# A change to a kernel

A Trainium2 kernel in raw Bass. Each change is traced through the code before it is run; then its result is given, and at the end why.

## The inputs

From the reference program:

~~~python
kernel_name = 'mk_decoder_preln_d1_seqx_r4_682b52'
~~~

The reference program's inputs, by name, type and shape:

~~~text
x: float32 [8, 512, 256]
ctx_1024: float32 [8, 64, 256]
mask_BxSxS2_if1: int32 [8, 512, 64]
L0_attn_w_qkv: float32 [768, 256]
L0_attn_w_out: float32 [256, 256]
L0_xattn_Wq: float32 [256, 256]
L0_xattn_bq: float32 [256]
L0_xattn_Wk: float32 [256, 256]
L0_xattn_bk: float32 [256]
L0_xattn_Wv: float32 [256, 256]
L0_xattn_bv: float32 [256]
L0_xattn_Wo: float32 [256, 256]
L0_xattn_bo: float32 [256]
L0_ffn_Wqkv: float32 [768, 256]
L0_ffn_bqkv: float32 [768]
L0_ffn_Wo: float32 [256, 256]
L0_ffn_bo: float32 [256]
L0_ffn_g1: float32 [256]
L0_ffn_be1: float32 [256]
L0_ffn_g2: float32 [256]
L0_ffn_be2: float32 [256]
L0_ffn_Wg: float32 [8, 256]
L0_ffn_W1: float32 [8, 256, 1024]
L0_ffn_b1: float32 [8, 1024]
L0_ffn_W2: float32 [8, 1024, 256]
L0_ffn_b2: float32 [8, 256]
~~~

## The kernel

This version passes the check below. Parts that the changes do not touch are left out, as marked.

~~~python
from contextlib import ExitStack
import concourse.bass as bass
from concourse import mybir
F32 = mybir.dt.float32
BF16 = mybir.dt.bfloat16
I32 = mybir.dt.int32
U32 = mybir.dt.uint32
ALU = mybir.AluOpType
ACT = mybir.ActivationFunctionType
AX = mybir.AxisListType
P = 128
B, S, D = 8, 512, 256
KD = D // P
TILES = S // P
HEADS, HD = 16, 16
WINDOW, PREFIX = 128, 16
CTX = 64
# ... lines 18 to 23 stand in the diff
QK_SCALE = HD ** -0.5
GROUP = 4
GROUPS = HEADS // GROUP
HEAD_COLS = 3 * 256 + 128
GROUP_COLS = GROUP * HEAD_COLS + 256
NEG = -(2.0 ** 30)
# ... lines 30 to 32 left out
        self.sem = ctx.enter_context(nc.semaphore(name))
        self.per, self.ahead = per, ahead
    def count(self, n, k):
        return n * self.per + (k + self.ahead)
def group_heads(g):
    return [8 * (g // 2) + 2 * j + g % 2 for j in range(GROUP)]
def wait_apart(eng, passed, sem, value):
    eng.wait_ge(sem, value)
    eng.sem_inc(passed.sem, 1)
# ... lines 42 to 47 left out
def layernorm_rstd(nc, pool, moments, veps, eps, half, rstd, sig_moments, sig_veps, sig_rstd, n):
    pool.wait_ge(sig_moments.sem, sig_moments.count(n, TILES))
    nc.gpsimd.tensor_tensor(veps[:, :], moments[:, :, 1], eps, ALU.add).then_inc(sig_veps.sem, 1)
    pool.wait_ge(sig_veps.sem, sig_veps.count(n, 1))
    nc.gpsimd.tensor_tensor(rstd[:, :], veps[:, :], half, ALU.pow).then_inc(sig_rstd.sem, 1)
def layernorm_apply(nc, dve, x, out, moments, rstd, sig_rstd, sig_done, n):
    dve.wait_ge(sig_rstd.sem, sig_rstd.count(n, 1))
    for c in range(TILES):
        nc.vector.tensor_scalar(out[:, c, :], x[:, c, :], moments[:, c, 0:1], rstd[:, c:c + 1],
# ... lines 57 to 63 stand in the diff
CROSS_SUMS, WINDOW_SUMS = KD, GROUPS
def attention_program(nc, t, mem, later_loads):
    ctx = ExitStack()
    with ctx:
        def sb(name, shape, dt=F32):
            return ctx.enter_context(nc.sbuf_tensor(name, shape, dt))
        def signal(name, per, ahead=0):
            return Signal(ctx, nc, name, per, ahead)
        def cross_signal(name, per, ahead=0):
            return Signal(ctx, nc, name, per, ahead - per)
        identf = sb("identf", [P, P])
# ... lines 75 to 82 stand in the diff
        ctx_rows = sb("ctx_rows", [P, D])
        head_rows = sb("head_rows", [P, 8])
        w_qkv = sb("w_qkv", [P, KD, 3 * D])
        w_out = sb("w_out", [P, KD, D])
# ... lines 87 to 90 left out
        b_q2 = sb("b_q2", [P, KD])
        b_q2s = sb("b_q2s", [P, KD])
# ... lines 93 to 107 left out
        xn = sb("xn", [P, TILES, D])
        xn2 = sb("xn2", [P, TILES, D])
        xT = sb("xT", [P, KD, S])
# ... lines 111 to 118 stand in the diff
        top_prefix = sb("top_prefix", [P, 2, HEADS])
        top2 = sb("top2", [P, TILES, HEADS])
        shift = sb("shift", [P, TILES, P], BF16)
        shiftT = sb("shiftT", [P, S], BF16)
        shift2 = sb("shift2", [P, TILES, P], BF16)
        shiftT2 = sb("shiftT2", [P, S], BF16)
        probs = sb("probs", [P, 2, GROUP_COLS])
        rden = sb("rden", [P, S])
        oT = sb("oT", [P, KD, S])
        oT2 = sb("oT2", [P, KD, S])
# ... lines 129 to 133 left out
        ctxT = sb("ctxT", [P, KD, 2, CTX])
        k2 = sb("k2", [P, KD, 8, CTX])
        v2 = sb("v2", [P, D])
        v2pair = sb("v2pair", [P, D])
        q2T = sb("q2T", [P, KD, S])
        x2 = sb("x2", [P, TILES, D])
        ps_max = mem["ps_a"]
# ... lines 141 to 146 stand in the diff
        x_loaded = signal("x_loaded", 16)
        xres_loaded = signal("xres_loaded", 16)
        ctx_loaded = signal("ctx_loaded", 32)
# ... lines 150 to 155 left out
        ln2_stats = cross_signal("ln2_stats", TILES)
        ln2_moments = cross_signal("ln2_moments", TILES)
        ln2_veps = cross_signal("ln2_veps", 1)
        ln2_rstd = cross_signal("ln2_rstd", 1)
        ln2_done = cross_signal("ln2_done", TILES)
        work_full = signal("work_full", len(FILLS), -len(CROSS_FILLS))
        xT_ready = signal("xT_ready", KD)
        xT2_ready = cross_signal("xT2_ready", KD)
# ... lines 164 to 172 left out
        max_full = signal("max_full", CROSS_MAX + WINDOW_MAX, -CROSS_MAX)
        max_free = signal("max_free", CROSS_MAX + WINDOW_MAX, 2 - CROSS_MAX)
        top_joined = signal("top_joined", 1)
# ... lines 176 to 181 stand in the diff
        exp_full = signal("exp_full", CROSS_EXP + WINDOW_EXP, -CROSS_EXP)
        exp_done = signal("exp_done", CROSS_EXP + WINDOW_EXP, 2 - CROSS_EXP)
        probs_used = signal("probs_used", CROSS_SUMS + WINDOW_SUMS, 2 - CROSS_SUMS)
        out_recip = signal("out_recip", 2 * KD, -KD)
        out_free = signal("out_free", 2 * KD, 1 - KD)
        ctxT_ready = signal("ctxT_ready", 1)
        k2_ready = signal("k2_ready", 2)
        v2_biased = signal("v2_biased", 1)
        v2_ready = signal("v2_ready", 1)
        mask_ready = cross_signal("mask_ready", 1)
# ... lines 192 to 198 stand in the diff
        sp_passed = signal("waits_passed_sync", 0)
        def released(n, name):
            kind, k = name.rstrip("01"), int(name[-1]) if name[-1] in "01" else 0
            sig, count = {
                "xT": (xT_ready, k + 1), "q": (part_rest, k + 1), "k": (part_rest, k + 3), "v": (v_ready, 2 * k + 2),
                "vg": (vprefix_ready, 2), "shiftT": (shiftT_ready, 1), "ctxT": (ctxT_ready, 1), "k2": (k2_ready, 2),
                "v2": (v2_biased, 1), "out": (x1_ready, k + 1), "xT2_": (xT2_ready, k + 1), "q2_": (q2_ready, k + 1),
                "shiftT2": (shiftT2_ready, 1), "out2_": (x2_ready, k + 1),
            }[kind]
            return sig.sem, sig.count(n, count)
        def work_place(n, name):
            if isinstance(n, int) and n == 0:
                j = WINDOW_FILLS.index(name)
                return WINDOW_FILLS, j, j % 2
            order = CROSS_FILLS if isinstance(n, int) and n == B else FILLS
# ... lines 214 to 226 left out
        with nc.Block() as block:
            @block.sync
            def _(sp):
                n_const = 0
                def const(dst, src):
                    nonlocal n_const
                    sp.dma_start(dst, src).then_inc(consts_loaded.sem, 16)
                    n_const += 1
# ... lines 235 to 248 stand in the diff
                const(ctx_rows[:, :], t["c_ctx_rows"])
                const(head_rows[:, :], t["c_head_rows"])
                for dst, src in ((w_out, "w_outT"), (w_q2, "w_q2T"), (w_k2, "w_k2T"), (w_v2, "w_v2T"), (w_o2, "w_o2T")):
                    const(dst[:, :, :], t[src].rearrange("(k p) n -> p k n", p=P))
                const(b_q2[:, :], t["b_q2"])
                const(b_k2[:, :], t["b_k2"])
                const(b_v2[:, :], t["b_v2"].partition_broadcast(P))
                const(b_o2[:, :], t["b_o2"].partition_broadcast(P))
                assert n_const == N_CONST
                def split_side(n, side, stored):
                    for tile in range(KD):
                        for part, sig in enumerate((part_hi, part_mid, part_lo)):
                            sp.wait_ge(sig.sem, sig.count(n, KD * side + tile + 1))
                            sp.dma_start(t["qk_parts"][side, part, tile * P:(tile + 1) * P, :],
                                         parts[:, part, KD * side + tile, :]).then_inc(stored.sem, 16)
                    sp.wait_ge(stored.sem, stored.count(n, 16 * 6))
                    dst, order = ((q_rows, Q_PARTS), (k_rows, K_PARTS))[side]
                    for block_, part in enumerate(order):
                        sp.dma_start(dst[block_ * HD:(block_ + 1) * HD, :, :],
                                     t["qk_parts"][side, part].rearrange("(h r) s -> r h s", r=HD)
# ... lines 269 to 271 left out
                def iteration(n, last):
                    first = isinstance(n, int) and n == 0
                    if not first:
                        sp.wait_ge(ctxT_ready.sem, ctxT_ready.count(n, 0))
# ... lines 276 to 284 left out
                    if not first:
                        sp.wait_ge(x1_ready.sem, x1_ready.count(n, 2))
                    sp.dma_start(x_res[:, :, :], tiles_of(t["x"][n])).then_inc(xres_loaded.sem, 16)
# ... lines 288 to 293 stand in the diff
                    sp.wait_ge(x2_ready.sem, x2_ready.count(n, 2))
                    sp.dma_start(tiles_of(t["x2"][n - 1]), x2[:, :, :]).then_inc(x2_stored.sem, 16)
                iteration(0, False)
# ... lines 297 to 305 left out
            def _(pool):
                nc.gpsimd.memset(half[:, :], -0.5).then_inc(consts_set.sem, 1)
                nc.gpsimd.memset(eps[:, :], EPS).then_inc(consts_set.sem, 1)
# ... lines 309 to 318 stand in the diff
                        nc.gpsimd.tensor_tensor(parts[:, 2, j, :], rest[:, j, :], parts[:, 1, j, :],
                                                ALU.subtract).then_inc(part_lo.sem, 1)
                def ln_first(m):
                    layernorm_rstd(nc, pool, moments, veps, eps[:, :], half[:, :], rstd, ln_moments, ln_veps, ln_rstd, m)
                def iteration(n, window=True, cross=True, last=False):
                    if window:
                        low_parts(n, (0, 1))
                    if cross:
                        layernorm_rstd(nc, pool, moments2, veps2, eps[:, :], half[:, :], rstd2, ln2_moments, ln2_veps, ln2_rstd, n)
                    if window:
                        low_parts(n, (2, 3))
                    if cross:
                        nc.gpsimd.tensor_tensor(x1b[:, :, :], x1[:, :, :],
                                                b_o2[:, :].unsqueeze(1).broadcast_to([P, TILES, D]),
                                                ALU.add).then_inc(x1b_ready.sem, 1)
                    if window and not last:
# ... lines 335 to 340 stand in the diff
                iteration(B - 1, last=True)
                iteration(B, window=False)
            @block.vector
            def _(dve):
# ... lines 345 to 348 left out
                def split_rest(n, tiles):
                    for j in tiles:
                        ps = work_take(dve, n, ("q0", "q1", "k0", "k1")[j])
                        dve.wait_ge(part_hi.sem, part_hi.count(n, j + 1))
                        nc.vector.scalar_tensor_tensor(rest[:, j, :], ps, QK_SCALE if j < 2 else 1.0, parts[:, 0, j, :],
                                                       ALU.mult, ALU.subtract).then_inc(part_rest.sem, 1)
                def prefix_values(n):
                    ps = work_take(dve, n, "vg")
                    for odd in range(2):
                        nc.vector.tensor_tensor(v_prefix[:, odd, :], ps[:, 0:D], prefix_rows[:, odd, :],
                                                ALU.mult).then_inc(vprefix_ready.sem, 1)
# ... lines 360 to 378 left out
                def shift_parts(n, tops, out, hi, ready):
                    nc.vector.tensor_scalar(out[:, :, 0:HEADS], tops[:, :, :], -1.0, None,
                                            ALU.mult).then_inc(hi.sem, 1)
# ... lines 382 to 385 left out
                def normalise(n, k, out):
# ... lines 387 to 390 left out
                    nc.vector.tensor_tensor(out[:, k % KD, :], ps_out[:, 0, :], rden[:, :],
                                            ALU.mult).then_inc(out_free.sem, 1)
                def residual(n, names, base, out, sig):
                    for i, name in enumerate(names):
                        ps = work_take(dve, n, name)
                        nc.vector.tensor_tensor(out[:, 2 * i:2 * i + 2, :], ps.rearrange("p (c d) -> p c d", c=2),
                                                base[:, 2 * i:2 * i + 2, :], ALU.add).then_inc(sig.sem, 1)
                def context_keys(n):
                    ps = work_take(dve, n, "k2")
                    for tile in range(KD):
                        nc.vector.scalar_tensor_tensor(
                            k2[:, tile, :, :], ps[:, tile * CTX:(tile + 1) * CTX].unsqueeze(1).broadcast_to([P, 8, CTX]),
                            b_k2[:, tile:tile + 1], head_rows[:, :].unsqueeze(2).broadcast_to([P, 8, CTX]),
                            ALU.add, ALU.mult).then_inc(k2_ready.sem, 1)
                    ps = work_take(dve, n, "v2")
                    nc.vector.tensor_tensor(v2[:, :], ps[:, 0:D], b_v2[:, :], ALU.add).then_inc(v2_biased.sem, 1)
                    dve.wait_ge(v2_biased.sem, v2_biased.count(n, 1))
                    nc.vector.tensor_tensor(v2pair[:, :], v2[:, :], ctx_rows[:, :], ALU.mult).then_inc(v2_ready.sem, 1)
                def iteration(n, window=True, cross=True, last=False):
                    if window:
                        split_rest(n, (0, 1))
                    if cross:
# ... lines 413 to 415 left out
                        layernorm_statistics(nc, dve, x1, stats2, moments2, passed, ln2_stats, ln2_moments, n)
                    if window:
                        split_rest(n, (2, 3))
# ... lines 419 to 424 stand in the diff
                        nc.vector.tensor_scalar(mask_add[:, :, :, :],
                                                mask_in[:, :, :].unsqueeze(2).broadcast_to([P, TILES, 2, CTX]), 0, NEG_MASK,
                                                ALU.is_equal, ALU.mult).then_inc(mask_ready.sem, 1)
# ... lines 428 to 430 left out
                    if window:
# ... lines 432 to 436 left out
                        shift_parts(n, top, shift, shift_hi, shift_ready)
                    if cross:
                        for tile in range(KD):
# ... lines 440 to 453 stand in the diff
                dve.sem_inc(x2_stored.sem, 16)
                ln_first(0)
                iteration(0, cross=False)
# ... lines 457 to 459 left out
                iteration(B, window=False)
            @block.scalar
            def _(act):
                def copy_out(n, name, sig, pieces):
                    ps = work_take(act, n, name)
                    for out, src in pieces(ps):
                        nc.scalar.activation(out, src, ACT.Copy).then_inc(sig.sem, 1)
                def high_parts(n, tiles):
                    for j in tiles:
                        ps = work_take(act, n, ("q0", "q1", "k0", "k1")[j])
                        nc.scalar.activation(parts[:, 0, j, :], ps, ACT.Copy,
                                             scale=QK_SCALE if j < 2 else 1.0).then_inc(part_hi.sem, 1)
# ... lines 472 to 474 left out
                def shift_rows(n, name, out, sig):
                    ps = work_take(act, n, name)
                    nc.scalar.activation(out[:, :], ps.bitcast(BF16)[:, 0:S], ACT.Copy).then_inc(sig.sem, 1)
# ... lines 478 to 483 left out
                def iteration(n, window=True, cross=True):
                    if window:
                        for k in range(KD):
                            copy_out(n, f"xT{k}", xT_ready, lambda ps: [(xT[:, k, :], ps)])
                        high_parts(n, (0, 1))
                        high_parts(n, (2, 3))
                        for i in range(2):
                            copy_out(n, f"v{i}", v_ready, lambda ps: [
# ... lines 492 to 494 left out
                    if cross:
                        for k in range(KD):
                            copy_out(n, f"xT2_{k}", xT2_ready, lambda ps: [(xT2[:, k, :], ps)])
                        for tile in range(KD):
                            ps = work_take(act, n, f"q2_{tile}")
                            nc.scalar.activation(q2T[:, tile, :], ps, ACT.Identity, scale=QK_SCALE,
                                                 bias=b_q2s[:, tile:tile + 1]).then_inc(q2_ready.sem, 1)
                        shift_rows(n, "shiftT2", shiftT2, shiftT2_ready)
                        for tile in range(KD):
# ... lines 504 to 519 stand in the diff
            @block.tensor
            def _(pe):
                def features(n):
                    for k in range(KD):
                        ps = work_claim(pe, n, f"xT{k}")
                        pe.wait_ge(ln_done.sem, ln_done.count(n, TILES))
                        for c in range(TILES):
                            mm = nc.tensor.transpose(ps[:, c * P:(c + 1) * P], xn[:, c, k * P:(k + 1) * P], identf[:, :])
                        mm.then_inc(work_full.sem, 1)
                def queries_or_keys(n, tiles):
                    pe.wait_ge(xT_ready.sem, xT_ready.count(n, KD))
                    for j in tiles:
                        ps = work_claim(pe, n, ("q0", "q1", "k0", "k1")[j])
                        for k in range(KD):
                            mm = nc.tensor.matmul(ps, w_qkv[:, k, j * P:(j + 1) * P], xT[:, k, :],
                                                  start=(k == 0), stop=(k == KD - 1))
                        mm.then_inc(work_full.sem, 1)
                def values(n):
# ... lines 538 to 546 left out
                    for r in range(GROUP):
                        for k in range(KD):
                            mm = nc.tensor.matmul(ps[32 * r:32 * r + 32, 0:D], xT[:, k, 0:32], w_qkv[:, k, 2 * D:3 * D],
# ... lines 550 to 554 left out
                def window_scores(n, f):
                    if f < 4:
                        c, j, heads, width, mask = 0, f, 4, P, mask_qk[:, 1, P:2 * P]
                    else:
                        c = 1 if f < 12 else 2 + (f - 12) // 9
                        j = f - 4 if f < 12 else (f - 12) % 9
                        heads, width, mask = 2, 2 * P, mask_qk[:, min(c, 2) - 1, :]
                    q0 = c * P
                    ps = max_claim(n, CROSS_MAX + f)
                    if j < HEADS // heads:
                        nc.tensor.matmul(ps.rearrange("p (h k) -> p h k", h=heads), ident[:, :],
                                         mask.unsqueeze(1).broadcast_to([P, heads, width]),
# ... lines 567 to 579 stand in the diff
                    ps = work_claim(pe, n, name)
                    pe.wait_ge(ready.sem, ready.count(n, 1))
                    for c in range(TILES):
                        mm = nc.tensor.transpose(ps.bitcast(BF16)[:, c * P:(c + 1) * P], src[:, c, :], ident[:, :])
# ... lines 584 to 587 left out
                def window_shifted(n, g):
                    def add(ps, col, lhsT, rhs):
                        width = rhs.shape[-1]
                        return nc.tensor.matmul(ps[:, col:col + width], lhsT, rhs, start=False, stop=True,
                                                skip_group_check=True)
                    f = CROSS_EXP + 9 * g
                    for h in group_heads(g):
                        for tiles, lo, width in (((0, 1), 0, 512), ((2, 3), 256, 384)):
                            ps = exp_claim(n, f)
                            nc.tensor.matmul(ps[:, 0:width], ident[:, :], mask_kq[:, lo:lo + width] if lo == 0 else mask_kq[:, 256:640],
# ... lines 598 to 609 stand in the diff
                                              start=False, stop=True, skip_group_check=True)
                    mm.then_inc(exp_full.sem, 1)
                def out_claim(n, k):
                    pe.wait_ge(out_free.sem, out_free.count(n, k))
                def window_values(n, g):
# ... lines 615 to 622 left out
                    for kt in range(TILES + 1):
                        for side in range(2):
                            for j in range(GROUP):
                                w = slice(32 * (4 * tile + j), 32 * (4 * tile + j) + 32)
                                if kt < TILES:
                                    q0, q1 = kt * P, min(kt + 2, TILES) * P
                                    lhsT = v_half[:, odd, kt, w] if side == 0 else half_cols[:, odd, :]
                                    rhs = pr[:, HEAD_COLS * j + 256 * kt:HEAD_COLS * j + 256 * kt + q1 - q0]
                                else:
                                    q0, q1 = 256, 512
# ... lines 633 to 647 left out
                def context_features(n):
                    ps = work_claim(pe, n, "ctxT")
                    pe.wait_ge(ctx_loaded.sem, ctx_loaded.count(n, 32))
                    for k in range(KD):
                        mm = nc.tensor.transpose(ps[:, k * P:(k + 1) * P], ctx_in[:, k * P:(k + 1) * P], identf[:, :])
                    mm.then_inc(work_full.sem, 1)
                def context_kv(n):
                    ps = work_claim(pe, n, "k2")
                    pe.wait_ge(ctxT_ready.sem, ctxT_ready.count(n, 1))
                    for tile in range(KD):
                        for k in range(KD):
                            mm = nc.tensor.matmul(ps[:, tile * CTX:(tile + 1) * CTX], w_k2[:, k, tile * P:(tile + 1) * P],
                                                  ctxT[:, k, 0, :], start=(tile == 0 and k == 0), stop=(k == KD - 1),
                                                  skip_group_check=True)
                    mm.then_inc(work_full.sem, 1)
                    ps = work_claim(pe, n, "v2")
                    for k in range(KD):
                        mm = nc.tensor.matmul(ps[:, 0:D], ctxT[:, k, :, :].rearrange("p r c -> p (r c)"), w_v2[:, k, :],
                                              start=(k == 0), stop=(k == KD - 1))
                    mm.then_inc(work_full.sem, 1)
# ... lines 668 to 719 left out
                def iteration(n, window=True, cross=True):
                    if window:
                        features(n)
                        queries_or_keys(n, (0, 1))
                    if cross:
                        output(n, ("out0", "out1"), oT, w_out, 0)
                    if window:
                        queries_or_keys(n, (2, 3))
                        values(n)
                    if cross:
                        context_queries(n)
# ... lines 731 to 736 stand in the diff
                    if cross:
                        shift_transposes(n, "shiftT2", shift2, shift2_ready)
                    for i in range(PAIRS):
                        if cross:
                            context_shifted(n, i)
                        if window:
                            for f in range(ahead + 3 * i, ahead + 3 * i + 3):
                                window_scores(n, f)
                    if cross:
# ... lines 746 to 752 stand in the diff
                    if window:
                        window_shifted(n, 1)
                        window_values(n, 0)
# ... lines 756 to 775 stand in the diff
NO_TOKEN = float(1 << 20)
E, DF = 8, 1024
KF = DF // P
MH, MD = 4, 64
M_SCALE = MD ** -0.5
POS = 16
NGROUPS = S // (TILES * POS)
STEPS = B * S // P + E
TABLE = STEPS + 2
ROUTE_FILLS = ["out0", "out1", "yT0", "yT1", "logits", "ranks", "totals"]
MIX_FILLS = ["xT0", "xT1", "q0", "q1", "out0", "out1", "k0", "k1", "v0", "v1", "yT0", "yT1", "logits",
             "shiftT", "ranks", "totals"]
MIX_WORK = [f for f in MIX_FILLS if f not in ROUTE_FILLS]
def mixing_constants(ctx, nc, t):
    shapes = {
        "identf": ([P, P], F32, "c_identity"), "ident": ([P, P], BF16, "c_identity16"),
        "mask_pos": ([P, P], BF16, "c_mask_pos"),
        "sel_head": ([P, MH, P], BF16, "c_sel_head"),
# ... lines 794 to 816 left out
def mixing_program(nc, t, mem, consts, keep):
    ctx = ExitStack()
    with ctx:
        def sb(name, shape, dt=F32):
            return ctx.enter_context(nc.sbuf_tensor(name, shape, dt))
        def signal(name, per, ahead=0):
            return Signal(ctx, nc, name, per, ahead)
# ... lines 824 to 848 left out
        shift = sb("m_shift", [P, TILES, P], BF16)
        shiftT = sb("m_shiftT", [P, S], BF16)
# ... lines 851 to 882 left out
        consts_set = signal("m_consts_set", 0)
# ... lines 884 to 906 left out
        shiftT_ready = signal("m_shiftT_ready", 1)
# ... lines 908 to 960 left out
        with nc.Block() as block:
            @block.sync
            def _(sp):
# ... lines 964 to 988 left out
                sp.wait_ge(consts_set.sem, 9)
# ... lines 990 to 1002 left out
            def _(pool):
                nc.gpsimd.memset(half[:, :], -0.5).then_inc(consts_set.sem, 1)
                nc.gpsimd.memset(eps[:, :], EPS).then_inc(consts_set.sem, 1)
                nc.gpsimd.memset(shift[:, :, :], 0.0).then_inc(consts_set.sem, 1)
                nc.gpsimd.memset(ones16[:, :], 1.0).then_inc(consts_set.sem, 1)
                nc.gpsimd.memset(ones64[:, :], 1.0).then_inc(consts_set.sem, 1)
                nc.gpsimd.memset(kT[:, :, :], 0.0).then_inc(consts_set.sem, 1)
                nc.gpsimd.memset(rows[:, :, 2 * D:ROW], 0.0).then_inc(consts_set.sem, 1)
                nc.gpsimd.memset(filler[:, :], 0.0).then_inc(consts_set.sem, 1)
                pool.wait_ge(consts_set.sem, 8)
                nc.gpsimd.memset(filler[:, 2 * D:2 * D + 1], NO_TOKEN).then_inc(consts_set.sem, 1)
                nc.gpsimd.tensor_scalar(b_qs[:, :], b_q[:, :], M_SCALE, None, ALU.mult).then_inc(consts_set.sem, 1)
                nc.gpsimd.tensor_copy(token[:, :], token0[:, :]).then_inc(token_next.sem, 1)
                pool.wait_ge(consts_set.sem, 10)
# ... lines 1017 to 1019 left out
                def bias(n):
                    pool.wait_ge(ln_done.sem, ln_done.count(n, TILES))
                    nc.gpsimd.tensor_tensor(xnb[:, :, :], xn[:, :, :], b_o[:, :].unsqueeze(1).broadcast_to([P, TILES, D]),
                                            ALU.add).then_inc(xnb_ready.sem, 1)
                def iteration(n, work=True, route=True, last=False):
                    if route:
# ... lines 1026 to 1029 left out
                        nc.gpsimd.tensor_scalar(token[:, :], token[:, :], float(TILES * POS), None,
                                                ALU.add).then_inc(token_next.sem, 1)
# ... lines 1032 to 1054 left out
            def _(dve):
# ... lines 1056 to 1062 left out
                def values(n):
                    for i in range(2):
                        ps = work_take(dve, n, f"v{i}")
                        nc.vector.tensor_tensor(v[:, 2 * i:2 * i + 2, :], ps.rearrange("p (c d) -> p c d", c=2),
                                                b_v[:, :].unsqueeze(1).broadcast_to([P, 2, D]),
                                                ALU.add).then_inc(v_ready.sem, 1)
# ... lines 1069 to 1073 left out
                def shift_parts(n):
                    dve.wait_ge(max_free.sem, max_free.count(n, TILES))
                    nc.vector.tensor_scalar(shift[:, :, 0:MH], top[:, :, :], -1.0, None, ALU.mult).then_inc(shift_hi.sem, 1)
                    dve.wait_ge(shift_hi.sem, shift_hi.count(n, 1))
                    nc.vector.scalar_tensor_tensor(shift[:, :, MH:2 * MH], top[:, :, :], -1.0, shift[:, :, 0:MH],
                                                   ALU.mult, ALU.subtract).then_inc(shift_ready.sem, 1)
                def normalise(n, c):
# ... lines 1081 to 1083 left out
                    nc.vector.tensor_tensor(oT[:, :, c * P:(c + 1) * P],
                                            ps_out[:, c % 2, 0:D].rearrange("p (t q) -> p t q", t=KD),
                                            rden[:, c % 2, :].rearrange("p (t q) -> p t q", t=KD),
                                            ALU.mult).then_inc(out_free.sem, 1)
                def post_norm_statistics(n):
                    dve.wait_ge(xnb_ready.sem, xnb_ready.count(n, 0))
                    for i in range(2):
                        ps = work_take(dve, n, f"out{i}")
                        nc.vector.tensor_tensor(mixed[:, 2 * i:2 * i + 2, :], ps.rearrange("p (c d) -> p c d", c=2),
                                                xnb[:, 2 * i:2 * i + 2, :], ALU.add).then_inc(mixed_ready.sem, 1)
# ... lines 1094 to 1096 left out
                    for c in range(TILES):
                        nc.vector.scalar_tensor_tensor(mixed[:, c, :], mixed[:, c, :], moments1[:, c, 0:1], g1[:, :],
                                                       ALU.subtract, ALU.mult).then_inc(ln1_scaled.sem, 1)
                def post_norm_apply(n):
# ... lines 1101 to 1103 left out
                    for c in range(TILES):
                        nc.vector.scalar_tensor_tensor(rows[:, c, 0:D], mixed[:, c, :], rstd1[:, c:c + 1], be1[:, :],
                                                       ALU.mult, ALU.add).then_inc(y_ready.sem, 1)
                def choose(n):
# ... lines 1108 to 1114 left out
                    nc.vector.tensor_tensor(order[:, :, :], is_best[:, :, :], descending[:, :].unsqueeze(1).broadcast_to(wide),
                                            ALU.mult).then_inc(order_ready.sem, 1)
# ... lines 1117 to 1121 left out
                def slots(n):
# ... lines 1123 to 1125 left out
                    nc.vector.tensor_tensor(place[:, :, :], ps, next_row[:, 0, :].unsqueeze(1).broadcast_to(wide),
                                            ALU.add).then_inc(place_ready.sem, 1)
                    ps = work_take(dve, n, "totals")[:, 0:E]
                    nc.vector.tensor_tensor(next_row[:, 1, :], ps, next_row[:, 0, :], ALU.add).then_inc(next_row_ready.sem, 1)
                    dve.wait_ge(place_ready.sem, place_ready.count(n, 1))
                    nc.vector.tensor_tensor(own_place[:, :, :], place[:, :, :], chosen[:, :, :],
                                            ALU.mult).then_inc(own_place_ready.sem, 1)
                    dve.wait_ge(own_place_ready.sem, own_place_ready.count(n, 1))
                    nc.vector.tensor_reduce(slot_f[:, :], own_place[:, :, :], AX.X, ALU.add).then_inc(slot_f_ready.sem, 1)
# ... lines 1135 to 1191 left out
                dve.wait_ge(consts_set.sem, 10)
                dve.sem_inc(max_free.sem, 2)
                dve.sem_inc(out_free.sem, 2)
# ... lines 1195 to 1204 left out
            def _(act):
                def iteration(n, work=True, route=True):
# ... lines 1207 to 1224 left out
                    if work:
                        ps = work_take(act, n, "shiftT")
                        nc.scalar.activation(shiftT[:, :], ps.bitcast(BF16)[:, 0:S], ACT.Copy).then_inc(shiftT_ready.sem, 1)
# ... lines 1228 to 1231 left out
                act.wait_ge(consts_set.sem, 10)
                act.sem_inc(exp_done.sem, 2)
# ... lines 1234 to 1238 left out
            def _(pe):
# ... lines 1240 to 1264 left out
                def add(out, lhsT, rhs):
                    return nc.tensor.matmul(out, lhsT, rhs, start=False, stop=True, skip_group_check=True)
# ... lines 1267 to 1283 left out
                def shifted(n, c):
# ... lines 1285 to 1290 left out
                    if c == 0:
                        pe.wait_ge(shiftT_ready.sem, shiftT_ready.count(n, 1))
# ... lines 1293 to 1376 left out
                pe.wait_ge(consts_set.sem, 10)
                pe.sem_inc(probs_used.sem, 2)
                pe.sem_inc(next_row_ready.sem, 1)
                pe.sem_inc(place_ready.sem, 1)
# ... lines 1381 to 1386 left out
def expert_program(nc, t, mem, identf, keep):
    ctx = ExitStack()
    with ctx:
        def sb(name, shape, dt=F32):
            return ctx.enter_context(nc.sbuf_tensor(name, shape, dt))
        def signal(name, per, ahead=0):
            return Signal(ctx, nc, name, per, ahead)
# ... lines 1394 to 1415 left out
        consts_loaded = signal("e_consts_loaded", 0)
        consts_set = signal("e_consts_set", 0)
# ... lines 1418 to 1452 left out
        with nc.Block() as block:
            @block.sync
            def _(sp):
# ... lines 1456 to 1466 left out
                for dst, src in ((b2, "e_b2"), (g2, "e_g2"), (be2, "e_be2")):
                    sp.dma_start(dst[:, :], t[src].partition_broadcast(P)).then_inc(consts_loaded.sem, 16)
# ... lines 1469 to 1472 left out
            def _(pool):
                nc.gpsimd.memset(half[:, :], -0.5).then_inc(consts_set.sem, 1)
                nc.gpsimd.memset(eps[:, :], EPS).then_inc(consts_set.sem, 1)
                pool.wait_ge(consts_set.sem, 2)
                pool.wait_ge(consts_loaded.sem, 48)
                def residuals(i, u):
# ... lines 1479 to 1481 left out
                    nc.gpsimd.tensor_tensor(yb[:, u % 2, :], row[:, u % UNROLL, 0:D], b2[:, bass.ds(e * D, D)],
                                            ALU.add).then_inc(yb_ready.sem, 1)
                    nc.gpsimd.tensor_tensor(xb[:, u % 2, :], row[:, u % UNROLL, D:2 * D], be2[:, :],
                                            ALU.add).then_inc(xb_ready.sem, 1)
                def step(i, u):
# ... lines 1487 to 1490 left out
                    nc.gpsimd.tensor_tensor(veps[:, s:s + 1], moments[:, s, 1:2], eps[:, :], ALU.add).then_inc(veps_ready.sem, 1)
# ... lines 1492 to 1503 left out
            def _(dve):
# ... lines 1505 to 1515 left out
                def step(i, u):
# ... lines 1517 to 1521 left out
                    nc.vector.tensor_tensor(summed[:, s, :], ps_out[:, s, 0:D], yb[:, s, :], ALU.add).then_inc(sum_ready.sem, 1)
# ... lines 1523 to 1527 left out
                    nc.vector.scalar_tensor_tensor(scaled[:, s, :], summed[:, s, :], moments[:, s, 0:1], g2[:, :],
                                                   ALU.subtract, ALU.mult).then_inc(scaled_ready.sem, 1)
# ... lines 1530 to 1535 left out
                    nc.vector.scalar_tensor_tensor(result[:, s, :], scaled[:, s, :], rstd[:, s:s + 1], xb[:, s, :],
                                                   ALU.mult, ALU.add).then_inc(result_ready.sem, 1)
                dve.wait_ge(consts_loaded.sem, 48)
# ... lines 1539 to 1594 left out
def decoder_block(nc, t):
    t["x2"] = nc.dram_tensor("x2_rows", [B, S, D], F32, kind="Internal").ap()
    t["x2_groups"] = t["x2"].rearrange("s (g p) d -> g s p d", g=NGROUPS)
    t["qk_parts"] = nc.dram_tensor("qk_parts", [2, 3, D, S], BF16, kind="Internal").ap()
    t["sorted"] = nc.dram_tensor("sorted_rows", [E * REGION + SPARE_TILES * P, ROW], F32, kind="Internal").ap()
    with ExitStack() as ctx:
# ... lines 1601 to 1608 left out
        expert_program(nc, t, mem, consts["identf"], keep)
def constants():
    import numpy as np
    i = np.arange(P)
    eye = np.eye(P, dtype=np.float32)
# ... lines 1614 to 1627 stand in the diff
    half_cols = np.zeros((P, 2, 32))
    half_cols[:, 0, :HD] = half_cols[:, 1, HD:] = 1
    col = np.arange(D)
    odd = (col % 32) // HD
    prefix_rows = np.stack([(i[:, None] // 32 == (col // 32) % 4) & (odd == o) for o in range(2)], 1)
    sel_head = np.zeros((P, MH, P))
    for h in range(MH):
        sel_head[[h, MH + h], h] = 1
    e = np.arange(E)
    fp32 = {
        "c_identity": eye, "c_half_cols": half_cols, "c_prefix_rows": prefix_rows,
        "c_ctx_rows": i[:, None] // CTX == odd, "c_head_rows": i[:, None] // HD == np.arange(8),
        "c_descending": np.broadcast_to(E - e, (P, E)), "c_region0": np.broadcast_to(e * REGION, (P, E)),
        "c_token0": (i // POS * S + i % POS)[:, None] + POS * np.arange(TILES),
        "c_tile_rows": np.broadcast_to(P * np.arange(64), (P, 64)),
        "c_upto": np.broadcast_to((e[None, :] <= e[:, None]).reshape(-1), (P, E * E)),
        "c_steps": np.broadcast_to(np.arange(TABLE), (P, TABLE)),
    }
# ... lines 1646 to 1652 stand in the diff
    out.update({k: np.ascontiguousarray(np.asarray(v, np.float32)).astype(mybir.dt.np(BF16)) for k, v in bf16.items()})
    return out
def kernel(**inputs):
    import numpy as np
    import concourse.bacc as bacc
    from concourse.bass_utils import run_bass_kernel_spmd
    def array(name):
        return np.asarray(inputs[name])
    def columns(a):
        return a.reshape(-1, P).T
    laid = {"x": array("x"), "ctx": array("ctx_1024"), "mask": array("mask_BxSxS2_if1"),
            "w_qkvT": array("L0_attn_w_qkv").T, "w_outT": array("L0_attn_w_out").T,
            "b_q2": columns(array("L0_xattn_bq")), "b_k2": columns(array("L0_xattn_bk")),
# ... lines 1666 to 1686 left out
~~~

## The check

Each version is built for the chip and then run in the instruction-level simulator with its race detector on. The run must end, and the outputs must be finite and agree with the reference within bounds. A version can fail by a data race, a semaphore race, a deadlock, NaN or inf, wrong values, a read of memory that it has not written, or a refusal by the build. The simulator fills memory that was never written with NaN and refuses most reads of bytes that still belong to an earlier tile. The race detector takes semaphore waits and drains, with what follows from them, as order. Queue order serves between TensorE's matmuls and transposes, except in the row-tile case below; on another engine it does not order a compute instruction's write after an earlier compute instruction's read, whatever the distance. It also counts as data races, when nothing orders them, two engines on one PSUM bank and 32-partition quadrant, reads included; two matmuls from different row tiles of one tiling mode into one bank and quadrant; and two Pool instructions in which different Q7 cores both read or both write the same 16 partitions, the cores being counted from each operand's start partition. A wait on an engine's compute instruction covers its earlier compute instructions. Most reads of SBUF or PSUM bytes last written under another tensor's name are refused, padding included.

## Change 1, to the kernel above

~~~diff
--- before.py
+++ after.py
@@ -18,6 +18,7 @@
 PAIRS = HEADS // 2
 PARTS = 6
 SPLIT_ROWS = PARTS * HD
+SHIFT_ROWS = SPLIT_ROWS + 2
 Q_PARTS = (0, 0, 0, 1, 1, 2)
 K_PARTS = (0, 1, 2, 0, 1, 0)
 EPS = 1e-5
@@ -57,7 +58,7 @@
                                 ALU.subtract, ALU.mult).then_inc(sig_done.sem, 1)
 CROSS_FILLS = ["out0", "out1", "xT2_0", "xT2_1", "q2_0", "q2_1", "shiftT2", "out2_0", "out2_1"]
 FILLS = ["xT0", "xT1", "q0", "q1", "out0", "out1", "k0", "k1", "v0", "v1", "vg", "xT2_0", "xT2_1", "q2_0", "q2_1",
-         "shiftT2", "shiftT", "out2_0", "out2_1", "ctxT", "k2", "v2"]
+         "shiftT2", "shiftT", "ctxT", "k2", "v2", "out2_0", "out2_1"]
 WINDOW_FILLS = [f for f in FILLS if f not in CROSS_FILLS]
 CROSS_MAX, WINDOW_MAX = 2 * TILES, 30
 CROSS_EXP, WINDOW_EXP = PAIRS, 9 * GROUPS
@@ -75,8 +76,7 @@
         ident = sb("ident", [P, P], BF16)
         mask_qk = sb("mask_qk", [P, 2, 256], BF16)
         mask_kq = sb("mask_kq", [P, 640], BF16)
-        sel = sb("sel", [P, HEADS, P], BF16)
-        sel_prefix = sb("sel_prefix", [P, GROUPS, P], BF16)
+        mask_prefix = sb("mask_prefix", [P, 256], BF16)
         sel_pair = sb("sel_pair", [P, PAIRS, P], BF16)
         half_cols = sb("half_cols", [P, 2, 32])
         prefix_rows = sb("prefix_rows", [P, 2, D])
@@ -111,8 +111,8 @@
         xT2 = sb("xT2", [P, KD, S])
         parts = sb("parts", [P, 3, 4, S], BF16)
         rest = sb("rest", [P, 4, S])
-        q_rows = sb("q_rows", [SPLIT_ROWS, HEADS, S], BF16)
-        k_rows = sb("k_rows", [SPLIT_ROWS, HEADS, S], BF16)
+        q_rows = sb("q_rows", [SHIFT_ROWS, HEADS, S], BF16)
+        k_rows = sb("k_rows", [SHIFT_ROWS, HEADS, S], BF16)
         v_half = sb("v_half", [P, 2, TILES, D])
         v_prefix = sb("v_prefix", [P, 2, D])
         top = sb("top", [P, TILES, HEADS])
@@ -141,6 +141,7 @@
         ps_exp = mem["ps_b"]
         ps_out = mem["ps_c"]
         ps_work = mem["ps_d"]
+        first_loaded = signal("first_loaded", 0)
         consts_loaded = signal("consts_loaded", 0)
         consts_set = signal("consts_set", 0)
         later_loaded = signal("later_loaded", 0)
@@ -176,6 +177,7 @@
         shift_hi = signal("shift_hi", 1)
         shift_ready = signal("shift_ready", 1)
         shiftT_ready = signal("shiftT_ready", 1)
+        shift_stacked = signal("shift_stacked", 32)
         shift2_hi = cross_signal("shift2_hi", 1)
         shift2_ready = cross_signal("shift2_ready", 1)
         shiftT2_ready = cross_signal("shiftT2_ready", 1)
@@ -192,7 +194,7 @@
         q2_ready = cross_signal("q2_ready", 2)
         x1_ready = cross_signal("x1_ready", 2)
         x1b_ready = cross_signal("x1b_ready", 1)
-        x2_ready = cross_signal("x2_ready", 2)
+        x2_ready = cross_signal("x2_ready", 2, 2)
         x2_stored = cross_signal("x2_stored", 16, 16)
         passed = signal("waits_passed_vector", 0)
         pool_passed = signal("waits_passed_pool", 0)
@@ -235,14 +237,13 @@
                 def load_x(m):
                     sp.dma_start(x_in[:, :, :], t["x"][m].rearrange("(c p) d -> p c d", p=P)).then_inc(x_loaded.sem, 16)
                 load_x(0)
-                const(identf[:, :], t["c_identity"])
+                sp.dma_start(identf[:, :], t["c_identity"]).then_inc(first_loaded.sem, 16)
                 for k in range(KD):
-                    const(w_qkv[:, k, :], t["w_qkvT"][k * P:(k + 1) * P, :])
+                    sp.dma_start(w_qkv[:, k, :], t["w_qkvT"][k * P:(k + 1) * P, :]).then_inc(first_loaded.sem, 16)
                 const(ident[:, :], t["c_identity16"])
                 const(mask_qk[:, :, :], t["c_mask_qk"])
                 const(mask_kq[:, :], t["c_mask_kq"])
-                const(sel[:, :, :], t["c_sel"])
-                const(sel_prefix[:, :, :], t["c_sel_prefix"])
+                const(mask_prefix[:, :], t["c_mask_prefix"])
                 const(sel_pair[:, :, :], t["c_sel_pair"])
                 const(half_cols[:, :, :], t["c_half_cols"])
                 const(prefix_rows[:, :, :], t["c_prefix_rows"])
@@ -288,6 +289,10 @@
                     if not first:
                         sp.wait_ge(mask_ready.sem, mask_ready.count(n, 1))
                     sp.dma_start(mask_in[:, :, :], tiles_of(t["mask"][n])).then_inc(mask_loaded.sem, 16)
+                    sp.wait_ge(shiftT_ready.sem, shiftT_ready.count(n, 1))
+                    for part in range(2):
+                        sp.dma_start(q_rows[SPLIT_ROWS + part:SPLIT_ROWS + part + 1, :, :],
+                                     shiftT[part * HEADS:(part + 1) * HEADS, :]).then_inc(shift_stacked.sem, 16)
                     if not first:
                         store_x2(n)
                 def store_x2(n):
@@ -309,10 +314,7 @@
                 nc.gpsimd.memset(v_half[:, :, :, :], 0.0).then_inc(consts_set.sem, 1)
                 nc.gpsimd.memset(shift[:, :, :], 0.0).then_inc(consts_set.sem, 1)
                 nc.gpsimd.memset(shift2[:, :, :], 0.0).then_inc(consts_set.sem, 1)
-                pool.wait_ge(consts_set.sem, 4)
-                nc.gpsimd.memset(shift[:, :, 2 * HEADS:2 * HEADS + 1], 1.0).then_inc(consts_set.sem, 1)
-                pool.wait_ge(consts_loaded.sem, 16 * N_CONST)
-                nc.gpsimd.tensor_scalar(b_q2s[:, :], b_q2[:, :], QK_SCALE, None, ALU.mult).then_inc(consts_set.sem, 1)
+                nc.gpsimd.memset(k_rows[SPLIT_ROWS:SHIFT_ROWS, :, :], 1.0).then_inc(consts_set.sem, 1)
                 def low_parts(n, tiles):
                     for j in tiles:
                         pool.wait_ge(part_mid.sem, part_mid.count(n, j + 1))
@@ -335,6 +337,8 @@
                         ln_first(n + 1)
                 pool.wait_ge(consts_set.sem, 6)
                 ln_first(0)
+                pool.wait_ge(consts_loaded.sem, 16 * N_CONST)
+                nc.gpsimd.tensor_scalar(b_q2s[:, :], b_q2[:, :], QK_SCALE, None, ALU.mult).then_inc(consts_set.sem, 1)
                 iteration(0, cross=False)
                 with pool.Fori(1, B - 1) as n:
                     iteration(n)
@@ -419,6 +423,8 @@
                     if cross:
                         layernorm_apply(nc, dve, x1, xn2, moments2, rstd2, ln2_rstd, ln2_done, n)
                     if window:
+                        if isinstance(n, int) and n == 0:
+                            dve.wait_ge(consts_loaded.sem, 16 * N_CONST)
                         prefix_values(n)
                     if cross:
                         dve.wait_ge(mask_loaded.sem, mask_loaded.count(n, 0))
@@ -440,14 +446,15 @@
                             normalise(n, tile, oT2)
                         dve.wait_ge(x1b_ready.sem, x1b_ready.count(n, 1))
                         dve.wait_ge(x2_stored.sem, x2_stored.count(n, 0))
+                    if window:
+                        context_keys(n)
+                    if cross:
                         residual(n, ("out2_0", "out2_1"), x1b, x2, x2_ready)
                     if window:
                         normalise(n, KD, oT)
                         if not last:
                             ln_first(n + 1)
-                        context_keys(n)
                         normalise(n, KD + 1, oT)
-                dve.wait_ge(consts_loaded.sem, 16 * N_CONST)
                 dve.wait_ge(consts_set.sem, 6)
                 dve.sem_inc(max_free.sem, 2)
                 dve.sem_inc(out_free.sem, 1)
@@ -504,16 +511,15 @@
                             exps(n, tile, [(4 * tile + j, (512 * j, 512)) for j in range(4)])
                     if window:
                         shift_rows(n, "shiftT", shiftT, shiftT_ready)
+                        copy_out(n, "ctxT", ctxT_ready, lambda ps: [
+                            (ctxT[:, :, :, :].rearrange("p k r c -> p (k r c)"), ps[:, 0:KD * P])])
                         for g in range(GROUPS):
                             cols = [(HEAD_COLS * j + o, w) for j in range(GROUP) for o, w in ((0, 512), (512, 384))]
                             exps(n, CROSS_SUMS + g, list(enumerate(cols + [(GROUP * HEAD_COLS, 256)], CROSS_EXP + 9 * g)))
-                            if g == 1:
-                                copy_out(n, "ctxT", ctxT_ready, lambda ps: [
-                                    (ctxT[:, :, :, :].rearrange("p k r c -> p (k r c)"), ps[:, 0:KD * P])])
                 act.wait_ge(consts_set.sem, 6)
-                act.wait_ge(consts_loaded.sem, 16 * N_CONST)
                 act.sem_inc(exp_done.sem, 2)
                 iteration(0, cross=False)
+                act.wait_ge(consts_set.sem, 7)
                 with act.Fori(1, B) as n:
                     iteration(n)
                 iteration(B, window=False)
@@ -567,13 +573,13 @@
                                          start=True, stop=False, skip_group_check=True)
                         for i in range(heads):
                             h = heads * j + i
-                            mm = nc.tensor.matmul(ps[:, i * width:(i + 1) * width], q_rows[:, h, q0:q0 + P],
-                                                  k_rows[:, h, q0 + P - width:q0 + P], start=False,
+                            mm = nc.tensor.matmul(ps[:, i * width:(i + 1) * width], q_rows[0:SPLIT_ROWS, h, q0:q0 + P],
+                                                  k_rows[0:SPLIT_ROWS, h, q0 + P - width:q0 + P], start=False,
                                                   stop=True, skip_group_check=True)
                     else:
                         for h in range(HEADS):
-                            mm = nc.tensor.matmul(ps[:, h * PREFIX:(h + 1) * PREFIX], q_rows[:, h, q0:q0 + P],
-                                                  k_rows[:, h, 0:PREFIX], start=(h == 0), stop=True,
+                            mm = nc.tensor.matmul(ps[:, h * PREFIX:(h + 1) * PREFIX], q_rows[0:SPLIT_ROWS, h, q0:q0 + P],
+                                                  k_rows[0:SPLIT_ROWS, h, 0:PREFIX], start=(h == 0), stop=True,
                                                   skip_group_check=True)
                     mm.then_inc(max_full.sem, 1)
                 def shift_transposes(n, name, src, ready):
@@ -598,12 +604,11 @@
                                              start=True, stop=False, skip_group_check=True)
                             for i, kt in enumerate(tiles):
                                 q0, q1 = kt * P, min(kt + 2, TILES) * P
-                                add(ps, 256 * i, sel[:, h, :], shiftT[:, q0:q1])
                                 mm = add(ps, 256 * i, k_rows[:, h, kt * P:(kt + 1) * P], q_rows[:, h, q0:q1])
                             mm.then_inc(exp_full.sem, 1)
                             f += 1
                     ps = exp_claim(n, f)
-                    nc.tensor.matmul(ps[:, 0:256], sel_prefix[:, g, :], shiftT[:, 256:512], start=True, stop=False,
+                    nc.tensor.matmul(ps[:, 0:256], ident[:, :], mask_prefix[:, :], start=True, stop=False,
                                      skip_group_check=True)
                     for j, h in enumerate(group_heads(g)):
                         mm = nc.tensor.matmul(ps[32 * j:32 * j + 32, 0:256], k_rows[:, h, 0:32], q_rows[:, h, 256:512],
@@ -731,6 +736,8 @@
                         context_scores(n)
                     ahead = WINDOW_MAX - 3 * PAIRS
                     if window:
+                        if isinstance(n, int) and n == 0:
+                            pe.wait_ge(consts_loaded.sem, 16 * N_CONST)
                         pe.wait_ge(rows_loaded.sem, rows_loaded.count(n, 16 * 12))
                         for f in range(ahead):
                             window_scores(n, f)
@@ -746,7 +753,9 @@
                         context_values(n, 0)
                     if window:
                         shift_transposes(n, "shiftT", shift, shift_ready)
-                        pe.wait_ge(shiftT_ready.sem, shiftT_ready.count(n, 1))
+                        context_features(n)
+                        context_kv(n)
+                        pe.wait_ge(shift_stacked.sem, shift_stacked.count(n, 32))
                         window_shifted(n, 0)
                     if cross:
                         context_values(n, 1)
@@ -756,20 +765,19 @@
                     if cross:
                         output(n, ("out2_0", "out2_1"), oT2, w_o2, KD)
                     if window:
-                        context_features(n)
                         window_shifted(n, 2)
                         window_values(n, 1)
                         window_shifted(n, 3)
                         window_values(n, 2)
-                        context_kv(n)
                         window_values(n, 3)
-                pe.wait_ge(consts_loaded.sem, 16 * N_CONST)
+                pe.wait_ge(first_loaded.sem, 16 * (1 + KD))
                 pe.sem_inc(probs_used.sem, 2)
+                pe.sem_inc(x2_ready.sem, 2)
                 iteration(0, cross=False)
                 with pe.Fori(1, B) as n:
                     iteration(n)
                 iteration(B, window=False)
-N_CONST = 1 + KD + 10 + 5 + 4
+N_CONST = 9 + 5 + 4
 REGION = B * S + P
 SPARE_TILES = 10
 ROW = 2 * D + 4
@@ -1614,14 +1622,6 @@
     own = np.where(i[None, :] <= i[:, None], 0, NEG)
     previous = np.where(i[None, :] > i[:, None], 0, NEG)
     first = np.where(i[None, :] < PREFIX, 0, previous)
-    sel = np.zeros((P, HEADS, P))
-    for h in range(HEADS):
-        sel[[h, HEADS + h], h] = 1
-    sel_prefix = np.zeros((P, GROUPS, P))
-    for g in range(GROUPS):
-        for j, h in enumerate(group_heads(g)):
-            sel_prefix[[h, HEADS + h], g, 32 * j:32 * j + 32] = 1
-            sel_prefix[2 * HEADS, g, 32 * j + PREFIX:32 * j + 32] = NEG
     sel_pair = np.zeros((P, PAIRS, P))
     for h in range(HEADS):
         sel_pair[[h, HEADS + h], h // 2, CTX * (h % 2):CTX * (h % 2 + 1)] = 1
@@ -1646,7 +1646,7 @@
     bf16 = {
         "c_identity16": eye, "c_mask_qk": np.stack([np.concatenate([p, own], 1) for p in (first, previous)], 1),
         "c_mask_kq": np.concatenate([own.T, first.T, own.T, previous.T, own.T], 1),
-        "c_sel": sel, "c_sel_prefix": sel_prefix, "c_sel_pair": sel_pair, "c_sel_head": sel_head,
+        "c_mask_prefix": np.broadcast_to(np.where(i % 32 < PREFIX, 0, NEG)[:, None], (P, 256)), "c_sel_pair": sel_pair, "c_sel_head": sel_head,
         "c_mask_pos": np.where(i[:, None] % POS == i % POS, 0, NEG), "c_before": i[:, None] < i,
     }
     out = {k: np.ascontiguousarray(v, np.float32) for k, v in fp32.items()}
~~~

### Trace

1. The hunks, in order.
- `SHIFT_ROWS` = 6·16 + 2 = 98.
- `FILLS`: "ctxT", "k2", "v2" move ahead of "out2_0", "out2_1".
- `sel` and `sel_prefix` go; `mask_prefix` [128, 256] BF16 comes.
- `q_rows`, `k_rows` grow from 96 to 98 partitions.
- New semaphores `first_loaded`, `shift_stacked` (per 32); `x2_ready` gets ahead 2.
- SP: `identf` and `w_qkv` count on `first_loaded`; two new DMAs copy `shiftT` into `q_rows[96]` and `q_rows[97]`.
- Pool: a memset of `k_rows[96:98]` to 1.0; the `b_q2s` scaling moves after `ln_first(0)`.
- DVE: the `consts_loaded` wait moves before `prefix_values(0)`; `context_keys` moves before the out2 residual.
- ACT: the ctxT copy moves before the window exps; the `consts_loaded` wait goes; `consts_set >= 7` is added.
- PE: scores slice `0:SPLIT_ROWS`; the `sel` matmuls go; context work moves earlier; PE starts on `first_loaded`; `pe.sem_inc(x2_ready.sem, 2)`.
- `N_CONST` = 18; the constants are updated.

2. Constant counts. SP `const` calls: ident, mask_qk, mask_kq, mask_prefix, sel_pair, half_cols, prefix_rows, ctx_rows, head_rows = 9, then 5 weights and 4 biases = 18, equal to `N_CONST`. `first_loaded` gets 3 DMAs, and PE waits for 16·3 = 48, the full total. `consts_set` gets half, eps, v_half, shift, shift2, k_rows = 6, then `b_q2s` = 7.

3. Can the waits `consts_set >= 6` be met by different increments? The seventh follows `pool.wait_ge(consts_set.sem, 6)` on Pool, so 6 always means the six memsets. ACT first reads `b_q2s` in cross work at n = 1, behind `act.wait_ge(consts_set.sem, 7)`. Closed.

4. Early readers without `consts_loaded`. PE at n = 0 runs `features` (identf), `queries_or_keys` and `values` (w_qkv), all under `first_loaded`. `ident` and `mask_qk` are first read in `window_scores`, after the new wait. DVE reads `prefix_rows` right after its own new wait, and `b_k2`, `head_rows`, `ctx_rows` later. ACT reads no loaded constant in the printed window lines.

5. Order of the work fills per engine. PE issues shiftT, ctxT, k2, v2, out2_0, out2_1, as in `FILLS`. ACT takes shiftT then ctxT; DVE takes k2, v2, then out2. In `FILLS` (22 names) ctxT is index 17, k2 18, v2 19, out2_0 20, out2_1 21, and xT0, xT1 of the next trip come two places after those. Lines 214 to 226 (`work_claim`) are left out.

6. `x2_ready` arithmetic. Before: `cross_signal(…, 2)` gave ahead −2, count(n, k) = 2n + k − 2. Now ahead = 2 − 2 = 0, count = 2n + k, with a start value of 2 from PE. The residual of trip n (n ≥ 1) brings the value to 2n + 1 and 2n + 2. `store_x2(n)` waits for count(n, 2) = 2n + 2: 4 at n = 1, 10 at n = 4, 18 at n = 8. That matches. The claim of xT0 in trip n + 1 depends on out2_0 of trip n, count(n, 1) = 2n + 1. At n = 0 inside the hardware loop that is 1, with no residual ever run, and the pre-increment meets it.

7. Is the pre-increment ordered with its waits? PE waits for 1 and 2 after its own `sem_inc`. Could a DVE increment meet those instead? DVE's first increment is in trip 1, after `work_take` of a fill PE made later. SP's wait for 4 needs all increments: 2 + 1 + 1. The wait for 1 is jumped over by an increment of 2; the Trainium skill does not say how a checker treats that. The single increment is still the only one able to meet it.

8. New DMAs, read side. `sp.wait_ge(shiftT_ready.sem, shiftT_ready.count(n, 1))` precedes the reads of `shiftT[0:16]` and `[16:32]`. The next write is `shift_rows(n + 1)` on ACT, behind the PE fill shiftT(n + 1), which PE issues after its wait `shift_stacked >= 32n + 32`. Ordered. Two DMAs share the semaphore, but only totals 32, 64, … 256 are waited for, and trip n + 1's DMAs depend on PE having passed trip n's wait.

9. New DMAs, write side. Does writing `q_rows[96:98]` for trip n race with `window_shifted(n − 1)`? `shiftT_ready(n)` follows ACT's copy, which follows the `work_full` increment on the shiftT transposes of trip n. The Trainium skill page "PSUM — Partial Sum Buffer" states that matmuls start and complete in program order, so the earlier readers are done. Within trip n the scores read only `0:SPLIT_ROWS`, disjoint partitions. Shapes: destination [1, 16, 512], source [16, 512], 8192 BF16 elements each, in head-major order; each SBUF side takes partitions from dim 0 only. Whether the builder accepts differing ranks is not printed.

10. Can SP's new wait deadlock? `shiftT_ready(n)` needs the row loads and PE, ACT, DVE work of trip n that come before shiftT. Cross work of trip n needs `mask_loaded` and `xres_loaded` of trip n − 1 (`count(n, 0)`), already issued. DVE's `x2_stored.count(n, 0)` refers to the previous store. `context_features(n)` waits `ctx_loaded.count(n, 32)`; that load sits in left-out lines 276 to 284, before the new wait, behind `ctxT_ready.count(n, 0)`. No cycle.

11. PE now claims "v2" earlier. "v2" needs ctxT released by ACT, which copies it straight after shiftT. "k2" is released in `context_keys(n)`, after `normalise(n, 1, oT2)`, which needs `context_values(n, 1)` on PE. PE's claim needing k2's release is out2_0, issued after `context_values(n, 1)`. `window_shifted(n, 0)` comes before it and needs exps from ACT; ACT's cross exps need `context_shifted`, issued earlier. The chain runs through.

12. Does `context_keys(n)` overwrite `k2` and `v2pair` while cross work still reads them? `k2` is read by `context_scores` and `context_shifted`, all before the "k2" fill that DVE takes. `v2pair` is read by `context_values(n, 1)`, which PE issues after `context_kv(n)`. DVE reaches `context_keys` after `normalise(n, 1, oT2)`, which reads the `ps_out` result of that call; its wait is in left-out lines 387 to 390. `v2pair` is written after `dve.wait_ge(v2_biased…)`. `ctxT` is rewritten by ACT after the ctxT fill, later on PE than `context_kv(n − 1)`.

13. The memset `k_rows[96:98]` starts at partition 96, a quadrant boundary, in SBUF, legal for Pool. Its neighbours write other tensors from partition 0, so no two cores write the same bytes. The core-counting rule would place core 0 on partitions 96 to 111 here; the preceding memset of `shift2` has core 6 there, with no wait between. By the rule as worded, different cores writing the same 16 partitions is a race, if it applies across tensors.

14. Testing that: the removed line was preceded by a wait, but it rewrote `shift` itself. The rule names partitions, not bytes. All other printed Pool instructions start at partition 0, so nothing printed exempts this one. The memsets of v_half, shift, shift2 take long and are unordered against it.

15. Values. Row 96 holds −top rounded, row 97 the remainder; contracted with ones they add the shift per head and query. K = 98 runs as a full tile. The prefix bank starts with `mask_prefix`, NEG on rows i % 32 ≥ 16, and each head's matmul adds scores plus shift. Equivalent.

16. Weighing. Counts, fill order, values and the DMA orders close. The open item is steps 13 and 14: a Pool write starting at partition 96 directly after full-partition Pool writes with no wait, met at the very start on every schedule. A data race is forecast; a pass is the alternative if the rule needs shared bytes.

Verdict before the run: it fails with a data race (chance of passing: 42 in 100).

### Result

The version failed with a data race.

~~~text
RaceCondition: Serialization hazard (Pool instruction with Q7 core 6 writing SBUF partitions 96-111 then Pool instruction with Q7 core 0 writing SBUF partitions 96-111): the earlier instruction is Pool instruction #9 and engine Pool is only synchronized with Pool instructions through #4 when the current instruction issues; two Q7 cores both reading, or both writing, the same 16 SBUF partitions at the same time can corrupt data and hang the Pool engine (seen on trn2 hardware). Make the Pool engine wait for the earlier instruction's completion before it issues the current one.
Earlier instruction:
I-310 :  PL Memset out=[dt.bfloat16@shift2_set:[[512, 128], [1, 512]]] mode=Const constant=0  update:S[consts_set]++1
Current instruction:
I-311 :  PL Memset out=[dt.bfloat16@k_rows_set+786432:[[8192, 2], [1, 8192]]] mode=Const constant=16256  update:S[consts_set]++1
~~~

## Trying a fix

Step 13 found this fault. I-310 is the `shift2` memset, with Q7 core 6 on partitions 96-111; I-311 is the `k_rows[SPLIT_ROWS:SHIFT_ROWS, :, :]` memset, with core 0 there. Pool has waited only through #4, short of #9. A wait for five `consts_set` counts must separate them.

~~~diff
--- before.py
+++ after.py
@@ -315,4 +315,5 @@
                 nc.gpsimd.memset(shift[:, :, :], 0.0).then_inc(consts_set.sem, 1)
                 nc.gpsimd.memset(shift2[:, :, :], 0.0).then_inc(consts_set.sem, 1)
+                pool.wait_ge(consts_set.sem, 5)
                 nc.gpsimd.memset(k_rows[SPLIT_ROWS:SHIFT_ROWS, :, :], 1.0).then_inc(consts_set.sem, 1)
                 def low_parts(n, tiles):
~~~

Five memsets precede the wait, so 5 is reachable and covers `shift2` and everything before it. The sixth increment follows that wait, and the existing wait for 6 separates the `k_rows` memset from `ln_first(0)`. No count or space total changes. The remaining risk is a second fault that this early stop hid: the copies into `q_rows[96:98]`, or the left-out claim code with the reordered fills and `x2_ready`. The printed orders close, so a pass is favoured. Chance of passing: 82 in 100.

The patched version passed the check.

The run confirms the cause and the patch in the simulator; the patched version was not run on a chip. The patch cures the fault: the wait for 5 needs all five earlier memsets complete, and it gives up only the overlap of the `k_rows` memset with them. The change stays whole. The forecast's doubt about left-out claim code did not come true in this run, though the reordered fills and the `x2_ready` start value were not tested alone.

## Why change 1 failed

The rule comes from the check's description and the message: two Pool instructions that nothing orders race when different Q7 cores both read or both write the same 16 partitions, with cores counted from each operand's start partition. Shared bytes are not needed. Before the change the printed Pool operands all started at partition 0, so each core kept its own partitions.

The message says such overlap can corrupt data and hang the Pool engine, seen on trn2 hardware. The Trainium skill's "GPSIMD Engine Reference" agrees that consecutive Pool instructions are no barrier between cores.

The trace in hindsight. Steps 13 and 14 decided it, and they hold. The message settles step 13's doubt, "if it applies across tensors": it does, so the chance of passing was set too high. The patched version differs by one wait and passes, so in the simulator the differing ranks of step 9, the jump by 2 in step 7 and the `v2pair` order of step 12 raise no fault. Steps 5, 6, 10, 11 and 12 rested on left-out lines; "take long" in step 14 was a guess.

To carry over. When a change adds a Pool instruction whose operand starts at a partition other than its Pool neighbours' start, count the cores from each start partition. Where different cores both read or both write the same 16 partitions, look for a semaphore wait that covers the earlier instruction, or an explicit drain, between the two instructions, even if the tensors differ. When a Pool wait is deleted together with the line it guarded, check what now follows without it.
